# A change to a kernel

A Trainium2 kernel in raw Bass. Each change is traced through the code before it is run; then its result is given, and at the end why.

## The reference

~~~python
import numpy as np
import jax
import jax.numpy as jnp
def _softmax(x, axis=-1):
    return jax.nn.softmax(x, axis=axis)
def _gelu(x):
    return jax.nn.gelu(x, approximate=True)
def _silu(x):
    return jax.nn.silu(x)
def _sigmoid(x):
    return jax.nn.sigmoid(x)
def _layernorm(x, axis=-1, eps=1e-05):
    m = jnp.mean(x, axis=axis, keepdims=True)
    v = jnp.var(x, axis=axis, keepdims=True)
    return (x - m) / jnp.sqrt(v + eps)
def _scatter_add(tgt, idx, src, axis=0):
    return tgt.at[idx].add(src)
def _segment_sum(src, seg, n):
    return jax.ops.segment_sum(src, seg, n)
kernel_name = 'mk_rec_standalone_d1_rec_r8_303928'
def setup_inputs(seed: int=0):
    np.random.seed(seed)
    _w = jnp.asarray
    def _rec_inputs():
        import jax
        import jax.numpy as jnp
        _rk = jax.random.key(seed)
        r_inputs = -0.000154849 + 1.00019 * jax.random.normal(jax.random.fold_in(_rk, 1), (512, 40, 64), jnp.float32)
        return r_inputs
    r_inputs = _rec_inputs()
    def _L0_rec_setup():
        import jax, jax.numpy as jnp
        import numpy as np
        FIELD_NUM = 40
        EMBED_DIM = 64
        BATCH = 256
        _I, _J = np.triu_indices(FIELD_NUM, k=1)
        PAIR_I = jnp.asarray(_I)
        PAIR_J = jnp.asarray(_J)
        key = jax.random.key(seed)
        k1, k2 = jax.random.split(key)
        inputs = jax.random.normal(k1, (BATCH, FIELD_NUM, EMBED_DIM), dtype=jnp.float32)
        w = jax.random.normal(k2, (EMBED_DIM, EMBED_DIM), dtype=jnp.float32) * (1.0 / EMBED_DIM) ** 0.5
        return {'inputs': inputs, 'w': w}
    _L0_rec_all = _L0_rec_setup()
    _L0_rec_in = {k: v for k, v in _L0_rec_all.items() if k in ('w',)}
    del _L0_rec_all
    return {'r_inputs': r_inputs, 'L0_rec_w': _L0_rec_in['w']}
def reference(r_inputs, L0_rec_w):
    import jax
    import jax.numpy as jnp
    def _L0_rec_ref(inputs, w):
        import jax, jax.numpy as jnp
        import numpy as np
        FIELD_NUM = 40
        EMBED_DIM = 64
        BATCH = 256
        _I, _J = np.triu_indices(FIELD_NUM, k=1)
        PAIR_I = jnp.asarray(_I)
        PAIR_J = jnp.asarray(_J)
        xw = jnp.einsum('bfd,de->bfe', inputs, w)
        p = xw[:, PAIR_I, :] * inputs[:, PAIR_J, :]
        B = inputs.shape[0]
        return p.reshape(B, -1)
    y = _L0_rec_ref(r_inputs, L0_rec_w)
    return y
_drawn_inputs = setup_inputs
def setup_inputs(seed=0):
    import zlib
    import numpy as np
    out = dict(_drawn_inputs(seed))
    spreads = {}
    factors = {}
    for name, (base, spread) in spreads.items():
        noise = np.random.default_rng([zlib.crc32(name.encode()), seed]).standard_normal(out[name].shape)
        drawn = base * np.exp(spread * noise) if base else spread * noise
        out[name] = jnp.asarray(drawn.astype(out[name].dtype))
    for name, factor in factors.items():
        out[name] = (out[name] * factor).astype(out[name].dtype)
    return out
~~~

## The kernel

This version passes the check below.

~~~python
from contextlib import ExitStack
import concourse.bass as bass
from concourse import mybir
F32 = mybir.dt.float32
ALU = mybir.AluOpType
P = 128
BANK = 512
PAIR = 2
GROUP = 8
EARLY_PART = 4
DMA_DONE = 16
LAST_FIELDS = 20
LINE = 256
CHUNK_FIELDS = [2, 2, 3, 4, 5, 7, 16, 4, 5, 7, 11, 15, 5, 7, 11, 15, 5, 7, 8, 17]
RING_PAIRS = 640
TURNS = 4
def rec_pair_products(nc: bass.Bass, x: bass.AP, w: bass.AP, out: bass.AP):
    batch, fields, dim = x.shape
    tiles = batch // P
    groups = fields // GROUP
    row = fields * dim
    assert batch == tiles * P and fields == groups * GROUP and PAIR * dim == P
    def pair_start(i):
        return i * (fields - 1) - i * (i - 1) // 2
    fields_in_order = [(t, i, t * pair_start(fields - 1) + pair_start(i)) for t in range(tiles) for i in range(fields - 1)]
    assert sum(CHUNK_FIELDS) == len(fields_in_order)
    chunk_firsts = [sum(CHUNK_FIELDS[:c]) for c in range(len(CHUNK_FIELDS))]
    chunks = [fields_in_order[first:first + count] for first, count in zip(chunk_firsts, CHUNK_FIELDS)]
    chunk_start = [chunk[0][2] for chunk in chunks] + [tiles * pair_start(fields - 1)]
    chunk_pairs = [end - start for start, end in zip(chunk_start, chunk_start[1:])]
    ring_start = [0]
    for pairs, following in zip(chunk_pairs, chunk_pairs[1:]):
        end = ring_start[-1] + pairs
        ring_start.append(end if end + following <= RING_PAIRS else 0)
    displaced = [max((e for e in range(c) if ring_start[e] < ring_start[c] + chunk_pairs[c]
                      and ring_start[c] < ring_start[e] + chunk_pairs[e]), default=None) for c in range(len(chunks))]
    assert all(e is None or c - e <= TURNS for c, e in enumerate(displaced))
    group_last_chunk = [max(c for c, chunk in enumerate(chunks) for t, i, _ in chunk if t * groups + i // GROUP == n)
                        for n in range(tiles * groups)]
    later_groups = [(t, g) for t in range(tiles) for g in range(groups)][1:]
    x_rows = x.rearrange("(p t) f d -> p (t f d)", t=tiles)
    out_rows = out.rearrange("(p t) c -> p (t c)", t=tiles)
    early = GROUP * dim
    most = tiles * row - LAST_FIELDS * dim
    with ExitStack() as ctx:
        def sbuf(name, shape):
            return ctx.enter_context(nc.sbuf_tensor(name, shape, F32, align_bytes=LINE))
        def psum(name, shape):
            return ctx.enter_context(nc.psum_tensor(name, shape, F32))
        def sem(name):
            return ctx.enter_context(nc.semaphore(name))
        ident = sbuf("ident", [P, P])
        w_twice = sbuf("w_twice", [P, dim])
        x_sb = sbuf("x_sb", [P, tiles * row])
        xw_sb = sbuf("xw_sb", [P, row])
        xT_sb = sbuf("xT_sb", [P, 2, GROUP // PAIR, P])
        xwT_sb = sbuf("xwT_sb", [P, 2, GROUP // PAIR, P])
        products = sbuf("products", [P, RING_PAIRS * dim])
        xT_ps = [psum(f"xT_ps{n}", [P, GROUP // PAIR, P]) for n in range(2)]
        xwT_ps = [psum(f"xwT_ps{n}", [P, GROUP // PAIR, P]) for n in range(2)]
        xw_ps = [psum(f"xw_ps{n}", [P, GROUP // PAIR, P]) for n in range(2)]
        first_ps = psum("first_ps", [P, PAIR, BANK])
        ident_zeroed = sem("ident_zeroed")
        ident_ready = sem("ident_ready")
        w_landed = [sem("w_landed0"), sem("w_landed1")]
        x_first_early_landed = sem("x_first_early_landed")
        x_first_late_landed = sem("x_first_late_landed")
        x_second_landed = sem("x_second_landed")
        x_most_landed = sem("x_most_landed")
        x_last_landed = sem("x_last_landed")
        first_turned = sem("first_turned")
        first_turned_copied = sem("first_turned_copied")
        first_projected = sem("first_projected")
        first_ready = sem("first_ready")
        turned = sem("turned")
        turned_copied = sem("turned_copied")
        projected = sem("projected")
        projected_copied = sem("projected_copied")
        turned_back = sem("turned_back")
        xw_ready = sem("xw_ready")
        chunk_ready = sem("chunk_ready")
        stored = [sem(f"stored{n}") for n in range(TURNS)]
        def sync_program(sp):
            sp.dma_start(x_sb[:, 0:early], x_rows[:, 0:early]).then_inc(x_first_early_landed, DMA_DONE)
            sp.dma_start(x_sb[:, early:row], x_rows[:, early:row]).then_inc(x_first_late_landed, DMA_DONE)
            sp.dma_start(x_sb[:, row:2 * row], x_rows[:, row:2 * row]).then_inc(x_second_landed, DMA_DONE)
            sp.dma_start(x_sb[:, 2 * row:most], x_rows[:, 2 * row:most]).then_inc(x_most_landed, DMA_DONE)
            sp.dma_start(x_sb[:, most:tiles * row], x_rows[:, most:tiles * row]).then_inc(x_last_landed, DMA_DONE)
            sp.wait_ge(x_most_landed, DMA_DONE)
            for c, pairs in enumerate(chunk_pairs):
                sp.wait_ge(chunk_ready, c + 1)
                sp.dma_start(out_rows[:, chunk_start[c] * dim:chunk_start[c + 1] * dim],
                             products[:, ring_start[c] * dim:(ring_start[c] + pairs) * dim]).then_inc(stored[c % TURNS], DMA_DONE)
            for n in range(TURNS):
                sp.wait_ge(stored[n], DMA_DONE * len(chunks[n::TURNS]))
        def gpsimd_program(pool):
            nc.gpsimd.memset(ident[:, :], 0.0).then_inc(ident_zeroed, 1)
            pool.wait_ge(ident_zeroed, 1)
            nc.gpsimd.affine_select(out=ident[:, :], in_=ident[:, :], compare_op=ALU.not_equal, fill=1.0, base=0,
                                    pattern=[[-1, P]], channel_multiplier=1).then_inc(ident_ready, 1)
        def tensor_program(pe):
            def turn_first_part(part):
                for k in range(EARLY_PART // PAIR):
                    at = (part * EARLY_PART + k * PAIR) * dim
                    last = nc.tensor.transpose(xT_ps[part][:, k, :], x_sb[:, at:at + P], ident[:, :])
                last.then_inc(first_turned, 1)
            def project_first_side(part, side):
                d_rows = slice(side * dim, (side + 1) * dim)
                for pair in range(EARLY_PART // PAIR):
                    last = nc.tensor.matmul(first_ps[:, side, pair * dim:(pair + 1) * dim],
                                            xT_sb[d_rows, part, pair, :], w_twice[d_rows, :], start=True, stop=True)
                last.then_inc(first_projected, 1)
            def first_group():
                turn_first_part(0)
                turn_first_part(1)
                pe.wait_ge(first_turned_copied, 1)
                for side, landed in enumerate(w_landed):
                    pe.wait_ge(landed, DMA_DONE)
                    project_first_side(0, side)
                pe.wait_ge(first_turned_copied, 2)
                for side in range(PAIR):
                    pe.wait_ge(first_ready, side + 1)
                    project_first_side(1, side)
            def turn(n):
                t, g = later_groups[n]
                for k in range(GROUP // PAIR):
                    at = t * row + (g * GROUP + k * PAIR) * dim
                    last = nc.tensor.transpose(xT_ps[n % 2][:, k, :], x_sb[:, at:at + P], ident[:, :])
                last.then_inc(turned, 1)
            def project(n):
                pe.wait_ge(turned_copied, n + 1)
                for side in range(PAIR):
                    d_rows = slice(side * dim, (side + 1) * dim)
                    last = nc.tensor.matmul(xwT_ps[n % 2][d_rows, :, :], w_twice[d_rows, :], xT_sb[d_rows, n % 2, :, :],
                                            start=True, stop=True)
                last.then_inc(projected, 1)
            def turn_back(n):
                pe.wait_ge(projected_copied, n + 1)
                for k in range(GROUP // PAIR):
                    last = nc.tensor.transpose(xw_ps[n % 2][:, k, :], xwT_sb[:, n % 2, k, :], ident[:, :])
                last.then_inc(turned_back, 1)
            def x_of_group(n):
                if n == 0:
                    pe.wait_ge(x_first_late_landed, DMA_DONE)
                elif later_groups[n] == (1, 0):
                    pe.wait_ge(x_second_landed, DMA_DONE)
                elif later_groups[n] == (2, 0):
                    pe.wait_ge(x_most_landed, DMA_DONE)
                    pe.wait_ge(x_last_landed, DMA_DONE)
            pe.wait_ge(ident_ready, 1)
            pe.wait_ge(x_first_early_landed, DMA_DONE)
            first_group()
            x_of_group(0)
            turn(0)
            for n in range(len(later_groups)):
                if n + 1 < len(later_groups):
                    x_of_group(n + 1)
                    turn(n + 1)
                project(n)
                if n > 0:
                    turn_back(n - 1)
            turn_back(len(later_groups) - 1)
        def scalar_program(act):
            def copy_first_turned(part):
                act.wait_ge(first_turned, part + 1)
                nc.scalar.copy(xT_sb[:, part, 0:EARLY_PART // PAIR, :],
                               xT_ps[part][:, 0:EARLY_PART // PAIR, :]).then_inc(first_turned_copied, 1)
            def copy_first_projected(part, side):
                act.wait_ge(first_projected, part * PAIR + side + 1)
                nc.scalar.copy(
                    xw_sb[:, part * EARLY_PART * dim:(part + 1) * EARLY_PART * dim].rearrange(
                        "p (pair side e) -> p side pair e", side=PAIR, e=dim)[:, side, :, :],
                    first_ps[:, side, 0:EARLY_PART // PAIR * dim].rearrange("p (pair e) -> p pair e", e=dim)
                ).then_inc(first_ready, 1)
            def copy_turned(n):
                act.wait_ge(turned, n + 1)
                nc.scalar.copy(xT_sb[:, n % 2, :, :], xT_ps[n % 2][:, :, :]).then_inc(turned_copied, 1)
            def copy_projected(n):
                act.wait_ge(projected, n + 1)
                nc.scalar.copy(xwT_sb[:, n % 2, :, :], xwT_ps[n % 2][:, :, :]).then_inc(projected_copied, 1)
            def copy_back(n):
                t, g = later_groups[n]
                act.wait_ge(turned_back, n + 1)
                if t > 0:
                    act.wait_ge(chunk_ready, group_last_chunk[(t - 1) * groups + g] + 1)
                nc.scalar.copy(xw_sb[:, g * GROUP * dim:(g + 1) * GROUP * dim].rearrange("p (k c) -> p k c", c=P),
                               xw_ps[n % 2][:, :, :]).then_inc(xw_ready, 1)
            for h, landed in enumerate(w_landed):
                act.dma_start(w_twice[h * dim:(h + 1) * dim, :], w).then_inc(landed, DMA_DONE)
            copy_first_turned(0)
            copy_first_turned(1)
            for part in range(GROUP // EARLY_PART):
                for side in range(PAIR):
                    copy_first_projected(part, side)
            copy_turned(0)
            for n in range(len(later_groups)):
                if n + 1 < len(later_groups):
                    copy_turned(n + 1)
                copy_projected(n)
                if n > 0:
                    copy_back(n - 1)
            copy_back(len(later_groups) - 1)
        def vector_program(dve):
            dve.wait_ge(x_first_early_landed, DMA_DONE)
            dve.wait_ge(x_first_late_landed, DMA_DONE)
            for c, chunk in enumerate(chunks):
                if displaced[c] is not None:
                    dve.wait_ge(stored[displaced[c] % TURNS], DMA_DONE * (displaced[c] // TURNS + 1))
                for t, i, start in chunk:
                    if t == 0 and i < PAIR:
                        dve.wait_ge(first_ready, i + 1)
                    elif t == 0 and i == EARLY_PART:
                        dve.wait_ge(first_ready, PAIR * PAIR)
                    elif (t > 0 or i > 0) and i % GROUP == 0:
                        dve.wait_ge(xw_ready, t * groups + i // GROUP)
                    later = fields - 1 - i
                    at = (ring_start[c] + start - chunk_start[c]) * dim
                    x_at = t * row + (i + 1) * dim
                    last = nc.vector.tensor_tensor(
                        products[:, at:at + later * dim].rearrange("p (j e) -> p j e", e=dim),
                        xw_sb[:, i * dim:(i + 1) * dim].unsqueeze(1).to_broadcast([P, later, dim]),
                        x_sb[:, x_at:x_at + later * dim].rearrange("p (j e) -> p j e", e=dim), ALU.mult)
                last.then_inc(chunk_ready, 1)
        sync_program(nc.sync)
        gpsimd_program(nc.gpsimd)
        tensor_program(nc.tensor)
        scalar_program(nc.scalar)
        vector_program(nc.vector)
def kernel(r_inputs, L0_rec_w):
    import numpy as np
    import concourse.bacc as bacc
    from concourse.bass_utils import run_bass_kernel_spmd
    batch, fields, dim = r_inputs.shape
    arrays = {
        "x_dram": np.ascontiguousarray(r_inputs),
        "w_dram": np.ascontiguousarray(L0_rec_w),
    }
    nc = bacc.Bacc("TRN2", target_bir_lowering=False, num_devices=1, dynamic_dma_scratch_size=1024)
    ins = [nc.dram_tensor(name, a.shape, F32, kind="ExternalInput").ap() for name, a in arrays.items()]
    out_shape = (batch, fields * (fields - 1) // 2 * dim)
    out = nc.dram_tensor("out_dram", out_shape, F32, kind="ExternalOutput").ap()
    rec_pair_products(nc, *ins, out)
    return run_bass_kernel_spmd(nc, [arrays], core_ids=[0]).results[0]["out_dram"]
~~~

## The check

Each version is built for the chip and then run in the instruction-level simulator with its race detector on. The run must end, and the outputs must be finite and agree with the reference within bounds. A version can fail by a data race, a semaphore race, a deadlock, NaN or inf, wrong values, a read of memory that it has not written, or a refusal by the build. The simulator fills memory that was never written with NaN and refuses most reads of bytes that still belong to an earlier tile.

## Change 1, to the kernel above

~~~diff
--- before.py
+++ after.py
@@ -7,19 +7,21 @@
 BANK = 512
 PAIR = 2
 GROUP = 8
+WIDE = 16
 EARLY_PART = 4
+LOOPED_GROUPS = 7
+KEPT = 48
 DMA_DONE = 16
 LAST_FIELDS = 20
 LINE = 256
 CHUNK_FIELDS = [2, 2, 3, 4, 5, 7, 16, 4, 5, 7, 11, 15, 5, 7, 11, 15, 5, 7, 8, 17]
-RING_PAIRS = 640
+RING_PAIRS = 626
 TURNS = 4
 def rec_pair_products(nc: bass.Bass, x: bass.AP, w: bass.AP, out: bass.AP):
     batch, fields, dim = x.shape
     tiles = batch // P
-    groups = fields // GROUP
     row = fields * dim
-    assert batch == tiles * P and fields == groups * GROUP and PAIR * dim == P
+    assert batch == tiles * P and fields % GROUP == 0 and fields < KEPT and PAIR * dim == P
     def pair_start(i):
         return i * (fields - 1) - i * (i - 1) // 2
     fields_in_order = [(t, i, t * pair_start(fields - 1) + pair_start(i)) for t in range(tiles) for i in range(fields - 1)]
@@ -35,9 +37,9 @@
     displaced = [max((e for e in range(c) if ring_start[e] < ring_start[c] + chunk_pairs[c]
                       and ring_start[c] < ring_start[e] + chunk_pairs[e]), default=None) for c in range(len(chunks))]
     assert all(e is None or c - e <= TURNS for c, e in enumerate(displaced))
-    group_last_chunk = [max(c for c, chunk in enumerate(chunks) for t, i, _ in chunk if t * groups + i // GROUP == n)
-                        for n in range(tiles * groups)]
-    later_groups = [(t, g) for t in range(tiles) for g in range(groups)][1:]
+    groups = [(GROUP, GROUP)] + [(f, WIDE) for f in range(2 * GROUP, tiles * fields, WIDE)]
+    field_chunk = [max(c for c, chunk in enumerate(chunks) for t, i, _ in chunk if t * fields + i <= f)
+                   for f in range(tiles * fields)]
     x_rows = x.rearrange("(p t) f d -> p (t f d)", t=tiles)
     out_rows = out.rearrange("(p t) c -> p (t c)", t=tiles)
     early = GROUP * dim
@@ -52,13 +54,14 @@
         ident = sbuf("ident", [P, P])
         w_twice = sbuf("w_twice", [P, dim])
         x_sb = sbuf("x_sb", [P, tiles * row])
-        xw_sb = sbuf("xw_sb", [P, row])
-        xT_sb = sbuf("xT_sb", [P, 2, GROUP // PAIR, P])
-        xwT_sb = sbuf("xwT_sb", [P, 2, GROUP // PAIR, P])
+        xw_sb = sbuf("xw_sb", [P, KEPT * dim])
+        xT_sb = sbuf("xT_sb", [P, WIDE // PAIR, P])
+        xwT_sb = sbuf("xwT_sb", [P, WIDE // PAIR, P])
+        x_stage = sbuf("x_stage", [P, WIDE * dim])
         products = sbuf("products", [P, RING_PAIRS * dim])
-        xT_ps = [psum(f"xT_ps{n}", [P, GROUP // PAIR, P]) for n in range(2)]
-        xwT_ps = [psum(f"xwT_ps{n}", [P, GROUP // PAIR, P]) for n in range(2)]
-        xw_ps = [psum(f"xw_ps{n}", [P, GROUP // PAIR, P]) for n in range(2)]
+        xT_ps = psum("xT_ps", [P, WIDE // PAIR, P])
+        xwT_ps = psum("xwT_ps", [P, WIDE // PAIR, P])
+        xw_ps = psum("xw_ps", [P, WIDE // PAIR, P])
         first_ps = psum("first_ps", [P, PAIR, BANK])
         ident_zeroed = sem("ident_zeroed")
         ident_ready = sem("ident_ready")
@@ -72,6 +75,7 @@
         first_turned_copied = sem("first_turned_copied")
         first_projected = sem("first_projected")
         first_ready = sem("first_ready")
+        staged = sem("staged")
         turned = sem("turned")
         turned_copied = sem("turned_copied")
         projected = sem("projected")
@@ -101,14 +105,15 @@
         def tensor_program(pe):
             def turn_first_part(part):
                 for k in range(EARLY_PART // PAIR):
-                    at = (part * EARLY_PART + k * PAIR) * dim
-                    last = nc.tensor.transpose(xT_ps[part][:, k, :], x_sb[:, at:at + P], ident[:, :])
+                    n = part * EARLY_PART // PAIR + k
+                    last = nc.tensor.transpose(xT_ps[:, n, :], x_sb[:, n * P:(n + 1) * P], ident[:, :])
                 last.then_inc(first_turned, 1)
             def project_first_side(part, side):
                 d_rows = slice(side * dim, (side + 1) * dim)
                 for pair in range(EARLY_PART // PAIR):
+                    n = part * EARLY_PART // PAIR + pair
                     last = nc.tensor.matmul(first_ps[:, side, pair * dim:(pair + 1) * dim],
-                                            xT_sb[d_rows, part, pair, :], w_twice[d_rows, :], start=True, stop=True)
+                                            xT_sb[d_rows, n, :], w_twice[d_rows, :], start=True, stop=True)
                 last.then_inc(first_projected, 1)
             def first_group():
                 turn_first_part(0)
@@ -121,50 +126,53 @@
                 for side in range(PAIR):
                     pe.wait_ge(first_ready, side + 1)
                     project_first_side(1, side)
-            def turn(n):
-                t, g = later_groups[n]
-                for k in range(GROUP // PAIR):
-                    at = t * row + (g * GROUP + k * PAIR) * dim
-                    last = nc.tensor.transpose(xT_ps[n % 2][:, k, :], x_sb[:, at:at + P], ident[:, :])
+            def turn(columns):
+                for k in range(columns):
+                    last = nc.tensor.transpose(xT_ps[:, k, :], x_stage[:, k * P:(k + 1) * P], ident[:, :])
                 last.then_inc(turned, 1)
-            def project(n):
-                pe.wait_ge(turned_copied, n + 1)
-                for side in range(PAIR):
-                    d_rows = slice(side * dim, (side + 1) * dim)
-                    last = nc.tensor.matmul(xwT_ps[n % 2][d_rows, :, :], w_twice[d_rows, :], xT_sb[d_rows, n % 2, :, :],
-                                            start=True, stop=True)
+            def project(columns):
+                for half in range(PAIR):
+                    d_rows = slice(half * dim, (half + 1) * dim)
+                    for k in range(0, columns, BANK // P):
+                        last = nc.tensor.matmul(xwT_ps[d_rows, k:k + BANK // P, :], w_twice[d_rows, :],
+                                                xT_sb[d_rows, k:k + BANK // P, :], start=True, stop=True)
                 last.then_inc(projected, 1)
-            def turn_back(n):
-                pe.wait_ge(projected_copied, n + 1)
-                for k in range(GROUP // PAIR):
-                    last = nc.tensor.transpose(xw_ps[n % 2][:, k, :], xwT_sb[:, n % 2, k, :], ident[:, :])
+            def turn_back(columns):
+                for k in range(columns):
+                    last = nc.tensor.transpose(xw_ps[:, k, :], xwT_sb[:, k, :], ident[:, :])
                 last.then_inc(turned_back, 1)
-            def x_of_group(n):
-                if n == 0:
-                    pe.wait_ge(x_first_late_landed, DMA_DONE)
-                elif later_groups[n] == (1, 0):
-                    pe.wait_ge(x_second_landed, DMA_DONE)
-                elif later_groups[n] == (2, 0):
-                    pe.wait_ge(x_most_landed, DMA_DONE)
-                    pe.wait_ge(x_last_landed, DMA_DONE)
+            narrow = GROUP // PAIR
+            wide = WIDE // PAIR
             pe.wait_ge(ident_ready, 1)
             pe.wait_ge(x_first_early_landed, DMA_DONE)
             first_group()
-            x_of_group(0)
-            turn(0)
-            for n in range(len(later_groups)):
-                if n + 1 < len(later_groups):
-                    x_of_group(n + 1)
-                    turn(n + 1)
-                project(n)
-                if n > 0:
-                    turn_back(n - 1)
-            turn_back(len(later_groups) - 1)
+            pe.wait_ge(staged, 1)
+            turn(narrow)
+            pe.wait_ge(staged, 2)
+            turn(wide)
+            project(narrow)
+            pe.wait_ge(projected_copied, 1)
+            turn_back(narrow)
+            with pe.Fori(1, LOOPED_GROUPS + 1) as n:
+                pe.wait_ge(staged, n + 2)
+                turn(wide)
+                project(wide)
+                pe.wait_ge(projected_copied, n + 1)
+                turn_back(wide)
+            for n in range(LOOPED_GROUPS + 1, len(groups)):
+                if n + 1 < len(groups):
+                    pe.wait_ge(staged, n + 2)
+                    turn(wide)
+                else:
+                    pe.wait_ge(turned_copied, n + 1)
+                project(wide)
+                pe.wait_ge(projected_copied, n + 1)
+                turn_back(wide)
         def scalar_program(act):
             def copy_first_turned(part):
+                columns = slice(part * EARLY_PART // PAIR, (part + 1) * EARLY_PART // PAIR)
                 act.wait_ge(first_turned, part + 1)
-                nc.scalar.copy(xT_sb[:, part, 0:EARLY_PART // PAIR, :],
-                               xT_ps[part][:, 0:EARLY_PART // PAIR, :]).then_inc(first_turned_copied, 1)
+                nc.scalar.copy(xT_sb[:, columns, :], xT_ps[:, columns, :]).then_inc(first_turned_copied, 1)
             def copy_first_projected(part, side):
                 act.wait_ge(first_projected, part * PAIR + side + 1)
                 nc.scalar.copy(
@@ -172,19 +180,32 @@
                         "p (pair side e) -> p side pair e", side=PAIR, e=dim)[:, side, :, :],
                     first_ps[:, side, 0:EARLY_PART // PAIR * dim].rearrange("p (pair e) -> p pair e", e=dim)
                 ).then_inc(first_ready, 1)
+            def x_of_group(n):
+                first, count = groups[n]
+                if first <= fields < first + count:
+                    act.wait_ge(x_second_landed, DMA_DONE)
+                elif first <= 2 * fields < first + count:
+                    act.wait_ge(x_most_landed, DMA_DONE)
+                    act.wait_ge(x_last_landed, DMA_DONE)
+            def stage(n):
+                first, count = groups[n]
+                nc.scalar.copy(x_stage[:, 0:count * dim], x_sb[:, first * dim:(first + count) * dim]).then_inc(staged, 1)
             def copy_turned(n):
+                columns = groups[n][1] // PAIR
                 act.wait_ge(turned, n + 1)
-                nc.scalar.copy(xT_sb[:, n % 2, :, :], xT_ps[n % 2][:, :, :]).then_inc(turned_copied, 1)
+                nc.scalar.copy(xT_sb[:, 0:columns, :], xT_ps[:, 0:columns, :]).then_inc(turned_copied, 1)
             def copy_projected(n):
+                columns = groups[n][1] // PAIR
                 act.wait_ge(projected, n + 1)
-                nc.scalar.copy(xwT_sb[:, n % 2, :, :], xwT_ps[n % 2][:, :, :]).then_inc(projected_copied, 1)
+                nc.scalar.copy(xwT_sb[:, 0:columns, :], xwT_ps[:, 0:columns, :]).then_inc(projected_copied, 1)
             def copy_back(n):
-                t, g = later_groups[n]
+                first, count = groups[n]
+                at = first % KEPT
                 act.wait_ge(turned_back, n + 1)
-                if t > 0:
-                    act.wait_ge(chunk_ready, group_last_chunk[(t - 1) * groups + g] + 1)
-                nc.scalar.copy(xw_sb[:, g * GROUP * dim:(g + 1) * GROUP * dim].rearrange("p (k c) -> p k c", c=P),
-                               xw_ps[n % 2][:, :, :]).then_inc(xw_ready, 1)
+                if first >= KEPT:
+                    act.wait_ge(chunk_ready, field_chunk[first + count - 1 - KEPT] + 1)
+                nc.scalar.copy(xw_sb[:, at * dim:(at + count) * dim].rearrange("p (k c) -> p k c", c=P),
+                               xw_ps[:, 0:count // PAIR, :]).then_inc(xw_ready, 1)
             for h, landed in enumerate(w_landed):
                 act.dma_start(w_twice[h * dim:(h + 1) * dim, :], w).then_inc(landed, DMA_DONE)
             copy_first_turned(0)
@@ -192,15 +213,20 @@
             for part in range(GROUP // EARLY_PART):
                 for side in range(PAIR):
                     copy_first_projected(part, side)
+            act.wait_ge(x_first_late_landed, DMA_DONE)
+            stage(0)
             copy_turned(0)
-            for n in range(len(later_groups)):
-                if n + 1 < len(later_groups):
+            stage(1)
+            for n in range(len(groups)):
+                copy_projected(n)
+                if n + 1 < len(groups):
                     copy_turned(n + 1)
-                copy_projected(n)
-                if n > 0:
-                    copy_back(n - 1)
-            copy_back(len(later_groups) - 1)
+                copy_back(n)
+                if n + 2 < len(groups):
+                    x_of_group(n + 2)
+                    stage(n + 2)
         def vector_program(dve):
+            group_of = {first: n for n, (first, _) in enumerate(groups)}
             dve.wait_ge(x_first_early_landed, DMA_DONE)
             dve.wait_ge(x_first_late_landed, DMA_DONE)
             for c, chunk in enumerate(chunks):
@@ -211,14 +237,15 @@
                         dve.wait_ge(first_ready, i + 1)
                     elif t == 0 and i == EARLY_PART:
                         dve.wait_ge(first_ready, PAIR * PAIR)
-                    elif (t > 0 or i > 0) and i % GROUP == 0:
-                        dve.wait_ge(xw_ready, t * groups + i // GROUP)
+                    elif t * fields + i in group_of:
+                        dve.wait_ge(xw_ready, group_of[t * fields + i] + 1)
                     later = fields - 1 - i
                     at = (ring_start[c] + start - chunk_start[c]) * dim
+                    xw_at = (t * fields + i) % KEPT * dim
                     x_at = t * row + (i + 1) * dim
                     last = nc.vector.tensor_tensor(
                         products[:, at:at + later * dim].rearrange("p (j e) -> p j e", e=dim),
-                        xw_sb[:, i * dim:(i + 1) * dim].unsqueeze(1).to_broadcast([P, later, dim]),
+                        xw_sb[:, xw_at:xw_at + dim].unsqueeze(1).to_broadcast([P, later, dim]),
                         x_sb[:, x_at:x_at + later * dim].rearrange("p (j e) -> p j e", e=dim), ALU.mult)
                 last.then_inc(chunk_ready, 1)
         sync_program(nc.sync)
~~~

### Trace

1. Hunks in order.
 - Constants: `WIDE = 16`, `LOOPED_GROUPS = 7` and `KEPT = 48` are new. `RING_PAIRS` goes from 640 to 626.
 - Group tables: `groups` becomes a list of (first, count), and `field_chunk` replaces `group_last_chunk`.
 - SBUF: `xw_sb` holds 48 fields, `xT_sb` and `xwT_sb` become single buffers of 8 columns, and `x_stage` is new.
 - PSUM: three pairs of one-bank tensors become three tensors of `[P, 8, P]`.
 - Semaphores: `staged` is new.
 - PE: the first parts share one `xT_ps`. `turn` reads `x_stage`. `project` works in two column blocks. A `Fori` runs the middle groups.
 - ACT: it gains `x_of_group` and `stage`, and its loop is reordered.
 - DVE: waits go through `group_of`, and reads use `xw_at`.

2. Space. SBUF bytes per partition are ident 512, w_twice 256, x_sb 40960, xw_sb 12288, xT_sb 4096, xwT_sb 4096, x_stage 4096 and products 626*256 = 160256. The sum is 226560. The Trainium skill's SBUF page gives 224 KiB = 229376 active, so 2816 remain, and 1792 after `dynamic_dma_scratch_size=1024`. No further reservation is visible. PSUM: each `[P, 8, P]` fp32 tensor is 4096 bytes, or 2 banks. Three of them and `first_ps` make exactly 8 banks. It fits.

3. Does the smaller ring change the layout? Chunk pairs are 77, 73, 102, 122, 130, 140, 136, 150, 165, 189, 198, 192, 170, 196, 209, 168, 175, 203, 172, 153. Starts with 626 are 0, 77, 150, 252, 374, then 0 (504+140 = 644), 140, 276, 426, then 0 (591+189), 189, 387, then 0, 170, 366, then 0, 168, 343, then 0, 172. The highest end is 591. At 640 every wrap falls in the same place, so `displaced` and the `stored` waits are unchanged.

4. First group on PE. `turn_first_part(0)` writes `xT_ps[:, n, :]` for n = 0, 1 and its last transpose increments `first_turned`. `turn_first_part(1)` follows with no wait and writes n = 2, 3. Each column is 128 fp32 = 512 bytes, so columns 0 to 3 are bytes 0 to 2047: one bank, the first of `xT_ps`. Before the change the parts wrote `xT_ps[0]` and `xT_ps[1]`, which were separate banks.

5. What does ACT do meanwhile? `act.wait_ge(first_turned, part + 1)` with part 0 needs the value 1, which part 0 alone gives. Then `nc.scalar.copy(xT_sb[:, columns, :], xT_ps[:, columns, :])` reads columns 0 and 1 on all 128 partitions. Is part 1's write ordered against that read? PE's next wait is `pe.wait_ge(first_turned_copied, 1)`, and it stands after both `turn_first_part` calls. ACT's wait for 2 guards only the second copy. Nothing orders ACT's read of columns 0 and 1 against PE's write of columns 2 and 3.
 The bytes are disjoint, yet the bank and all four quadrants are shared. The Trainium skill's PSUM page says a TensorE write and a ScalarE read of one bank and quadrant collide even at different columns, and that guarding must go by bank. By contrast, `first_ps` in the same function is guarded: `pe.wait_ge(first_ready, side + 1)` stands before each side's bank is rewritten. Finding: an unordered PSUM bank conflict at the start of the kernel.

6. Steady loop, first trips. PE order is staged 1, turn(0), staged 2, turn(1), project(0), projected_copied 1, turn_back(0). ACT order is stage(0), copy_turned(0), stage(1), copy_projected(0), copy_turned(1), copy_back(0), stage(2).
 - `staged` 2 follows copy_turned(0) on ACT's FIFO, so turn(1) may overwrite `xT_ps` and project(0) may read `xT_sb`.
 - copy_turned(1) overwrites `xT_sb` after copy_projected(0) waited `projected` 1.
 - stage(2) overwrites `x_stage` after copy_turned(1) waited `turned` 2.
 - turn_back(1) overwrites `xw_ps` after `staged` 3, which follows copy_back(0).
 All these are closed for whole banks.

7. Middle and last trips. At n = 4 PE waits `staged` 6, turns group 5, projects group 4, waits `projected_copied` 5 and turns back. At n = 7 it waits `staged` 9. The static trip n = 8 waits `staged` 10, which stage(9) gives after copy_back(7). At n = 9, `pe.wait_ge(turned_copied, n + 1)` needs 10, and ACT's tenth copy_turned supplies it in its trip n = 8. The counts agree, with no cycle. How `Fori` lowers the register wait is not shown.

8. Operands. `project` writes `k:k + 4`, 512 fp32, which is one bank. `d_rows` starts at partitions 0 and 64 on both sides. The narrow trip runs k = 0 only, and columns 0 to 3 were written by copy_turned(0). Legal and initialised.

9. Reuse of `xw_sb`. Group n ≥ 3 starts at field 16n and displaces fields up to 16n-33.
 - n = 3 waits for chunk 4, which ends at field 15.
 - n = 5 looks up 47, giving chunk 8, which ends at 48 in group 3.
 - n = 8 looks up 95, giving chunk 14, which ends at 105 in group 6.
 - n = 9 looks up 111, giving chunk 15, which ends at 121 in group 7.
 Each needed chunk depends only on earlier groups, so there is neither deadlock nor early overwrite.

10. Moved x waits. Group 2 covers fields 32 to 47 and contains 40, so ACT waits `x_second_landed`. Group 5 starts at 80 and waits `x_most_landed` and `x_last_landed`. Groups 0 and 1 lie in tile 0, behind `x_first_late_landed`. DVE reaches field 40 after `xw_ready` 3 and field 80 after 6, both after those ACT waits. The keys 8, 16, 32 up to 144 never fall on a skipped i = 39.

11. Weighing. The steady pipeline, the ring, space and values hold on paper. The fault is step 5: merging the two `xT_ps` banks left PE's part 1 transposes running against ACT's part 0 copy in one bank. It is met in the first group and no wait removes it on any schedule. The forecast is a race report of the bank-conflict kind; the remaining doubt is whether disjoint columns of one bank are reported.

Verdict before the run: it fails with a data race (chance of passing: 18 in 100).

### Result

The version failed with a data race.

~~~text
PsumBankConflict: PSUM bank conflict (core 0): Activation READ(xT_ps) and the earlier PE WRITE(xT_ps) both use PSUM bank 0, partitions 0-31, and nothing orders them: the earlier instruction is PE instruction #4 and engine Activation is only synchronized with PE instructions through #2.
Prior Instruction I-109 :  PE Matmult out=[dt.float32@xT_ps_set+384:[[1024, 128], [1, 128]]] in=[dt.float32@ident_set:[[128, 128], [1, 128]], dt.float32@x_sb_set+384:[[10240, 128], [1, 128]]] start_tensor_calc=True stop_tensor_calc=True is_transpose=True tile_size=(128, 128) tile_position=(0, 0)  update:S[first_turned]++1
Current Instruction I-217 : ACT TensorCopy wait:S[first_turned]>=1 out=[dt.float32@xT_sb_set:[[1024, 128], [1, 256]]] in=[dt.float32@xT_ps_set:[[1024, 128], [1, 256]]]  update:S[first_turned_copied]++1
~~~

## Trying a fix

Step 5 found this fault: the prior instruction, PE #4, is part 1's `first_turned` transpose into `xT_ps` at +384, column 3; ACT's copy waits `first_turned` 1, covering PE only through #2. A repair must hold part 1 until `first_turned_copied` 1; moving the existing wait suffices.

~~~diff
--- before.py
+++ after.py
@@ -118,6 +118,6 @@
             def first_group():
                 turn_first_part(0)
+                pe.wait_ge(first_turned_copied, 1)
                 turn_first_part(1)
-                pe.wait_ge(first_turned_copied, 1)
                 for side, landed in enumerate(w_landed):
                     pe.wait_ge(landed, DMA_DONE)
~~~

Part 1 now writes the shared bank only after ACT's first copy has completed. That copy needs only `first_turned` 1, so no cycle arises, and no count or space changes. The next write, `turn(narrow)`, follows `staged` 1 and thus ACT's second copy. `project_first_side(0, side)` still follows the moved wait. The main remaining risk is a fault hidden behind this early stop, chiefly how `pe.Fori` handles its register waits. Chance of passing: 84 in 100.

The patched version passed the check.

The run confirms that ordering part 1's transposes after ACT's first copy removes the conflict and that the check finds no second fault, in `pe.Fori` either; the patched version was not run on a chip. The patch cures the fault. It gives up the overlap of those transposes with that copy. The word "must" in the try is too strong, since holding part 1 back is not the only repair: part 1 could instead use columns 4 and 5 of `xT_ps`, which lie in its second bank, with ACT's read following.

## Why change 1 failed

The deciding rule is the Trainium skill's PSUM page: guard by bank × quadrant, not by address. The check enforces it. In the kernel before the change the same issue order was safe because `xT_ps[part]` gave each part its own bank.

A run on the chip would be harmed if the accesses overlapped: the page reports PSUM_COLLISION and wrong data for such pairs, disjoint columns included. This version's chip run: not run.

The trace in hindsight. Step 5 decided it, resting on step 4's byte count; both hold.

The result settles step 11's doubt: disjoint columns of one bank are reported. The `Fori` lowering left open in step 7 sits unchanged in the patched version, so the check accepts it.

To carry over. When separate PSUM tensors are merged into one, recompute which bank each column lands in, and check that any two engines' accesses to one bank in the same 32-partition quadrant, reads and writes alike, are ordered even where the columns differ.
